# A change to a kernel

A Trainium2 kernel in Tile for eight cores. Each change is traced through the code before it is run; then its result is given, and at the end why.

## The inputs

From the reference program:

~~~python
kernel_name = 'mk_sandwich_d2_jaxref_r4_d745db'
~~~

The reference program's inputs, by name, type and shape, before any split over the cores:

~~~text
L0_attn_x: bfloat16 [4, 1024, 256]
L0_attn_wq: bfloat16 [256, 256]
L0_attn_bq: bfloat16 [256]
L0_attn_wk: bfloat16 [256, 256]
L0_attn_bk: bfloat16 [256]
L0_attn_wv: bfloat16 [256, 256]
L0_attn_bv: bfloat16 [256]
L0_attn_wo: bfloat16 [256, 256]
L0_attn_bo: bfloat16 [256]
L0_ffn_sg_w: bfloat16 [512, 256]
L0_ffn_su_w: bfloat16 [512, 256]
L0_ffn_sd_w: bfloat16 [256, 512]
L0_ffn_router_w: bfloat16 [8, 256]
L0_ffn_routing_bias: bfloat16 [8]
L0_ffn_wg: bfloat16 [8, 512, 256]
L0_ffn_wu: bfloat16 [8, 512, 256]
L0_ffn_wd: bfloat16 [8, 256, 512]
L1_attn_Wq: bfloat16 [256, 256]
L1_attn_bq: bfloat16 [256]
L1_attn_Wk: bfloat16 [256, 64]
L1_attn_bk: bfloat16 [64]
L1_attn_Wv: bfloat16 [256, 64]
L1_attn_bv: bfloat16 [64]
L1_attn_Wo: bfloat16 [256, 256]
L1_attn_bo: bfloat16 [256]
L1_ffn_gate_w: bfloat16 [8, 256]
L1_ffn_W1: bfloat16 [8, 384, 256]
L1_ffn_W2: bfloat16 [8, 256, 192]
L1_ffn_Ws1: bfloat16 [768, 256]
L1_ffn_Ws2: bfloat16 [256, 384]
~~~

## The kernel

This version passes the check below. Parts that the changes do not touch are left out, as marked.

~~~python
import concourse.bass as bass
import concourse.tile as tile
from concourse import mybir
from concourse.masks import make_identity
BF = mybir.dt.bfloat16
F32 = mybir.dt.float32
ALU = mybir.AluOpType
ACT = mybir.ActivationFunctionType
AX = mybir.AxisListType
RG = [list(range(8))]
SHIFT = 160.0
def input_shard_spec():
    r8 = ("core_a", "core_b", "hbm")
    r4 = ("core_a", "core_b")
    return {
        "L0_attn_x": (None, r8, None),
        "L0_ffn_wg": (r8, None, None),
        "L0_ffn_wu": (r8, None, None),
        "L0_ffn_wd": (r8, None, None),
        "L0_ffn_sg_w": (r4, "hbm"),
        "L0_ffn_su_w": (r4, "hbm"),
        "L0_ffn_sd_w": ("hbm", r4),
# ... lines 23 to 25 left out
def kernel(tc, ins, outs):
    nc = tc.nc
    out = outs[0]
    with tc.sbuf_pool(name="cst", bufs=1) as cst, tc.sbuf_pool(name="wk", bufs=2) as wk, tc.sbuf_pool(
        name="wk3", bufs=3
    ) as wk3, tc.psum_pool(name="psc", bufs=2) as psc, tc.psum_pool(name="pgen", bufs=2) as pgen, tc.psum_pool(
        name="pacc", bufs=1
    ) as pacc, tc.psum_pool(name="pav", bufs=1) as pav:
        def ct(shape, dt, name):
            return cst.tile(shape, dt, name=name)
        with tc.manual_schedule():
            emit(tc, nc, ins, out, cst, wk, wk3, psc, pgen, pacc, pav)
def emit(tc, nc, ins, out, cst, wk, wk3, psc, pgen, pacc, pav):
    def ct(shape, dt, name):
        return cst.tile(shape, dt, name=name)
    kp = "(k p) n -> p k n"
    DMA = nc.sync.dma_start
    x0 = ct([128, 4, 256], BF, "x0")
    wkv = ct([128, 2, 512], BF, "wkv")
    bkvr = ct([1, 512], BF, "bkvr")
    bqr = ct([1, 256], BF, "bqr")
    bor = ct([1, 256], BF, "bor")
# ... lines 48 to 53 left out
    row = "(o n) -> o n"
# ... lines 55 to 58 left out
    sgu = ct([128, 3, 128], BF, "sgu")
    wg = ct([128, 4, 256], BF, "wg")
    wu = ct([128, 4, 256], BF, "wu")
    wd = ct([128, 2, 512], BF, "wd")
# ... lines 63 to 95 left out
    ident = ct([128, 128], BF, "ident")
    make_identity(nc, ident[:])
    ones = ct([1, 512], BF, "ones")
# ... lines 99 to 109 left out
    wo0f = ct([128, 2, 256], F32, "wo0f")
    wq1 = ct([128, 2, 4, 4, 32], BF, "wq1")
    wk1 = ct([128, 2, 4, 32], BF, "wk1")
    def gen(dt=F32, n=512):
        return pgen.tile([128, n], dt, name="gen")
    def sct():
        return psc.tile([128, 1024], F32, name="sc")
    def transp(dst, src, np_=128):
        nc.tensor.transpose(dst, src, ident[0:np_, 0:np_])
    def copy(act, o, s):
        if act:
            nc.scalar.copy(o, s)
        else:
            nc.vector.tensor_copy(o, s)
    def stats(src):
        st = wk3.tile([128, 6], F32, name="st")
        mv = wk3.tile([128, 2], F32, name="mv")
        ve = wk3.tile([128, 1], F32, name="ve")
        rs = wk3.tile([128, 1], F32, name="rs")
        nc.vector.bn_stats(st[:], src)
        nc.vector.bn_aggr(mv[:], st[:])
        nc.gpsimd.tensor_scalar(ve[:], mv[:, 1:2], 1e-5, 1.0, ALU.add, ALU.mult)
        nc.gpsimd.tensor_tensor(rs[:], ve[:], nhalf[:], ALU.pow)
        return mv, rs
    def ln_tile(dst, src, mv, rs):
        nc.vector.tensor_scalar(dst, src, mv[:, 0:1], rs[:], ALU.subtract, ALU.mult)
    def drain(g):
        for _ in g:
            pass
    def seq(*gs):
        for g in gs:
            yield from g
    def weave(main, side, ratio):
        acc = 0.0
        live = True
        for _ in main:
            acc += ratio
            while live and acc >= 1:
                acc -= 1
                live = next(side, "end") != "end"
            yield
        yield from side
    xT0 = ct([128, 2, 512], BF, "xT0")
    kvc = ct([128, 4, 2, 17], F32, "kvc")
    qT0 = ct([128, 2, 512], F32, "qT0")
    xn0 = [wk3.tile([128, 256], BF, name="xn") for _ in range(2)]
    ln0 = [stats(x0[:, b, :]) for b in range(3)]
    def l0_in(b):
        if b == 1:
            ln0.append(stats(x0[:, 3, :]))
        xn = wk3.tile([128, 256], BF, name="xn")
        ln_tile(xn[:], x0[:, b, :], *ln0[b])
        tp = gen(BF, 1024)
        for kk in range(2):
            transp(tp[:, kk * 128 : kk * 128 + 128], xn[:, kk * 128 : kk * 128 + 128])
        nc.scalar.copy(
            xT0[:, :, b * 128 : b * 128 + 128], tp[:, 0:256].rearrange("p (k t) -> p k t", k=2)
        )
    def l0_kv(b):
        ps = sct()
        for kk in range(2):
            nc.tensor.matmul(
                ps[:, 0:512], xT0[:, kk, b * 128 : b * 128 + 128], wkv[:, kk, :], start=kk == 0, stop=False
            )
        nc.tensor.matmul(ps[:, 0:512], ones[:, 0:128], bkvr[:], start=False, stop=True)
        kf = wk.tile([128, 256], BF, name="kf")
        vf = wk.tile([128, 2, 129], BF, name="vf")
        mn = wk.tile([128, 256], F32, name="mn")
        ex = wk.tile([128, 256], F32, name="ex")
        nc.gpsimd.memset(vf[:, :, 128:129], 1.0)
        nc.scalar.activation(mn[:], ps[:, 0:256], ACT.Relu, scale=-1.0)
        nc.scalar.activation(ex[:], mn[:], ACT.Exp, scale=-1.0)
        nc.scalar.copy(vf[:, :, 0:128], ps[:, 256:512].rearrange("p (j n) -> p j n", j=2))
        nc.vector.scalar_tensor_tensor(kf[:], ps[:, 0:256], 0.0, ex[:], ALU.max, ALU.add)
        return ps, kf, vf
    def l0_state(b, ps, kf, vf):
        for j in range(2):
            nc.tensor.matmul(
                ps[:, 512 + j * 129 : 641 + j * 129],
                kf[:, j * 128 : j * 128 + 128],
                vf[:, j, :],
                start=j == 0,
                stop=True,
                skip_group_check=True,
            )
        tm = wk.tile([128, 2, 8, 16], F32, name="tm")
        p3 = ps[:, 512:770].rearrange("p (j n) -> p j n", j=2)
        nc.vector.tensor_tensor(
            tm[:],
            p3[:, :, 0:128].rearrange("p j (h e) -> p j h e", e=16),
            mask[:].unsqueeze(1).unsqueeze(3).to_broadcast([128, 2, 8, 16]),
            ALU.mult,
        )
        nc.vector.reduce_sum(kvc[:, b, :, 0:16], tm[:].rearrange("p j h e -> p j e h"), axis=AX.X)
        nc.vector.tensor_copy(kvc[:, b, :, 16], p3[:, :, 128])
    def l0_q(j):
        ps = gen()
        js = slice(j * 128, j * 128 + 128)
        for kk in range(2):
            nc.tensor.matmul(ps[:], wq0[:, kk, js], xT0[:, kk, :], start=kk == 0, stop=False)
        nc.tensor.matmul(ps[:], bqr[:, js], ones[:], start=False, stop=True)
        mq = wk.tile([128, 512], F32, name="wb")
        eq = wk.tile([128, 512], F32, name="wb1")
        nc.scalar.activation(mq[:], ps[:], ACT.Relu, scale=-1.0)
        nc.scalar.activation(eq[:], mq[:], ACT.Exp, scale=-1.0)
        nc.vector.scalar_tensor_tensor(qT0[:, j, :], ps[:], 0.0, eq[:], ALU.max, ALU.add)
    l0_in(0)
    l0_in(1)
    held = None
    for b in range(4):
        cur = l0_kv(b)
        if b + 2 < 4:
            l0_in(b + 2)
        if held:
            l0_state(b - 1, *held)
        held = cur
    l0_state(3, *held)
    kva = ct([128, 8, 136], F32, "evl")
    with tc.collective(replica_groups=RG, shared_outs=[kva[:]], sems=1) as cc:
        (rsem,) = cc.sems
        inc = cc.remote_dma_broadcast_einops(
            kva[:], kvc[:].rearrange("p b j e -> p (b j e)"), remote_sem=rsem, repeat="R p f -> S p R f"
        )
        cc.wait_inc(rsem, inc, acquire=[kva[:]])
    mysh = ct([128, 384], BF, "mysh")
    evsh = ct([128, 8, 384], BF, "evsh")
    myw = [ct([128, 768], BF, "myw%d" % i) for i in range(4)]
    evw = [ct([128, 8, 768], BF, "evw%d" % i) for i in range(4)]
    myl = ct([128, 1280], BF, "myl")
    def gather(dst, src):
        with tc.collective(replica_groups=RG, shared_outs=[dst[:]], sems=1) as cc:
            (rsem,) = cc.sems
            inc = cc.remote_dma_broadcast_einops(dst[:], src[:], remote_sem=rsem, repeat="R p f -> S p R f")
            cc.wait_inc(rsem, inc, acquire=[dst[:]])
    def w0_share():
        ps = gen(BF, 1024)
        for a in range(3):
            transp(ps[:, a * 128 : a * 128 + 128], sgu[:, a, :])
        nc.scalar.copy(mysh[:, 0:128], ps[:, 0:128])
        nc.scalar.mul(mysh[:, 128:256], ps[:, 128:256], 0.5)
        nc.scalar.copy(mysh[:, 256:384], ps[:, 256:384])
    def w0_expert(i):
        ps = gen(BF, 1024)
        for kk in range(2):
            ks = slice(kk * 128, kk * 128 + 128)
            transp(ps[:, kk * 128 : kk * 128 + 128], wg[:, i, ks])
            transp(ps[:, 256 + kk * 128 : 384 + kk * 128], wu[:, i, ks])
            transp(ps[:, 512 + kk * 128 : 640 + kk * 128], wd[:, kk, i * 128 : i * 128 + 128])
        copy(i % 2 == 0, myw[i][:], ps[:, 0:768])
    l0_q(0)
    w0_share()
    l0_q(1)
    for i in range(4):
        w0_expert(i)
    with tc.collective(
        replica_groups=RG, shared_outs=[evsh[:]] + [e[:] for e in evw], sems=5
    ) as cc:
        incs = []
        for k, (d, s) in enumerate([(evsh, mysh)] + list(zip(evw, myw))):
# ... lines 269 to 275 left out
    rwT = ct([128, 2, 8], F32, "rwT")
    gwT = ct([128, 2, 8], F32, "gwT")
    ps = gen(BF, 1024)
    for kk in range(2):
        ks = slice(kk * 128, kk * 128 + 128)
# ... lines 281 to 283 left out
    nc.scalar.copy(gwT[:].rearrange("p k e -> p (k e)"), ps[:, 16:32])
    nc.scalar.copy(wo0f[:], wo0[:])
    xr = ct([128, 4, 256], F32, "xr")
    xT = ct([128, 2, 512], BF, "xT")
    def chain(b, src, xin, rT, lg_of, act):
        mv1, rs1 = stats(src)
        yield
        t = wk.tile([128, 256], F32, name="ct")
        nmr = wk.tile([128, 1], F32, name="nmr")
        nc.vector.scalar_tensor_tensor(t[:], src, rs1[:], xin, ALU.mult, ALU.add)
        nc.vector.scalar_tensor_tensor(nmr[:], mv1[:, 0:1], -1.0, rs1[:], ALU.mult, ALU.mult)
        mv2, rs2 = stats(t[:])
        nc.gpsimd.tensor_scalar(xr[:, b, :], t[:], 1.0, nmr[:], ALU.mult, ALU.add)
        yield
        bt = slice(b * 128, b * 128 + 128)
        if rT is None:
            xf = wk.tile([128, 256], BF, name="xfb")
            ln_tile(xf[:], t[:], mv2, rs2)
            yield
            ps = gen(BF, 1024)
            for kk in range(2):
                transp(ps[:, kk * 128 : kk * 128 + 128], xf[:, kk * 128 : kk * 128 + 128])
            copy(act, xT[:, :, bt], ps[:, 0:256].rearrange("p (k t) -> p k t", k=2))
            yield
            return
        xf = wk.tile([128, 256], F32, name="xf")
        ln_tile(xf[:], t[:], mv2, rs2)
        yield
        ps = gen()
        for kk in range(2):
            nc.tensor.transpose(ps[:, kk * 128 : kk * 128 + 128], xf[:, kk * 128 : kk * 128 + 128], identf[:])
        xTf = wk.tile([128, 2, 128], F32, name="tm")
        nc.vector.tensor_copy(xTf[:], ps[:, 0:256].rearrange("p (k t) -> p k t", k=2))
        nc.gpsimd.tensor_copy(xT[:, :, bt], xTf[:])
        yield
        ps = gen()
        for kk in range(2):
            nc.tensor.matmul(ps[:, 0:8], xTf[:, kk, :], rT[:, kk, :], start=kk == 0, stop=kk == 1)
        yield from lg_of(b, ps[:, 0:8])
    xw, wbs = {}, {}
    wts0 = [ct([128, 8], BF, "wts%d" % b) for b in range(4)]
    def bcast_w(dst, lhs, act):
        n = len(lhs)
        for q in range(0, n, 4):
# ... lines 328 to 334 left out
            yield
    def small(n, dt=F32):
        return wk.tile([128, 8], dt, name=n)
    def route0(act):
        def f(b, lp):
            lg, th, pr, pm, m8 = small("lg"), small("th8"), small("pr"), small("pm"), small("m8")
            sm = wk.tile([128, 1], F32, name="sm")
            wts = wts0[b]
            nc.vector.tensor_tensor(lg[:], lp, rb[:], ALU.add)
            nc.scalar.activation(th[:], lg[:], ACT.Tanh, scale=0.5)
            nc.vector.max(m8[:], lg[:])
            yield
            nc.vector.tensor_scalar(pr[:], th[:], 1.0, None, ALU.add)
            nc.vector.scalar_tensor_tensor(pm[:], lg[:], m8[:, 1:2], pr[:], ALU.is_ge, ALU.mult)
            nc.vector.reduce_sum(sm[:], pm[:], axis=AX.X)
            nc.vector.reciprocal(sm[:], sm[:])
            nc.vector.tensor_scalar(wts[:], pm[:], sm[:], 0.5, ALU.mult, ALU.mult)
            yield
        return f
    def scale_x(b, act):
        wb = wk.tile([128, 8, 128], BF, name="wb")
        yield from bcast_w(wb, [wts0[b][:, e : e + 1].to_broadcast([128, 128]) for e in range(8)], act)
        xw[b] = wk.tile([128, 8, 2, 128], BF, name="xw")
        for e in range(8):
            nc.gpsimd.tensor_tensor(
                xw[b][:, e, :, :],
                xT[:, :, b * 128 : b * 128 + 128],
                wb[:, e : e + 1, :].to_broadcast([128, 2, 128]),
                ALU.mult,
            )
            if e % 2:
                yield
    def route1(act):
        def f(b, lp):
            lg, pr, pm, m8, nm = small("lg"), small("pr"), small("pm"), small("m8"), small("th8")
            sm = wk.tile([128, 1], F32, name="sm")
            wts = small("wts", BF)
            nc.vector.tensor_copy(lg[:], lp)
            nc.vector.max(m8[:], lg[:])
            nc.vector.tensor_scalar(nm[:], lg[:], m8[:, 0:1], None, ALU.subtract)
            nc.scalar.activation(pr[:], nm[:], ACT.Exp)
            yield
            nc.vector.reduce_sum(sm[:], pr[:], axis=AX.X)
            nc.vector.scalar_tensor_tensor(pm[:], lg[:], m8[:, 1:2], pr[:], ALU.is_ge, ALU.mult)
            nc.vector.reciprocal(sm[:], sm[:])
            nc.vector.tensor_scalar(wts[:], pm[:], sm[:], 0.5, ALU.mult, ALU.mult)
            wr = wk.tile([128, 8, 64], BF, name="wr")
            nc.gpsimd.tensor_copy(wr[:], wts[:].unsqueeze(2).to_broadcast([128, 8, 64]))
            yield
            lhs = []
            for p in range(4):
                for k in range(2):
                    lhs.append(wts[:, 2 * p + k : 2 * p + k + 1].to_broadcast([128, 128]))
                lhs.append(wr[:, 2 * p : 2 * p + 2, :].rearrange("p a c -> p (a c)"))
            wbs[b] = wk.tile([128, 12, 128], BF, name="wb1")
            yield from bcast_w(wbs[b], lhs, act)
        return f
    def ffn(units, silu, tiles, acc):
        n = len(units)
        hs = {}
        def gu(t):
            gl, ul, sc, _ = units[t]
            w = len(gl) * 128
            ps = tiles(t)
            first = True
            for side, lst in ((0, gl), (1, ul)):
                for s, (l0, l1, r0, r1) in enumerate(lst):
                    o = ps[:, side * w + s * 128 : side * w + s * 128 + 128]
                    nc.tensor.matmul(o, l0, r0, start=first, stop=False, skip_group_check=True)
                    nc.tensor.matmul(o, l1, r1, start=False, stop=True, skip_group_check=True)
                    first = False
            aa = wk3.tile([128, 256], BF, name="aa")
            hh = wk3.tile([128, 256], BF, name="hh")
            if silu:
                nc.scalar.activation(aa[:, 0:w], ps[:, 0:w], ACT.Silu)
            else:
                th = wk3.tile([128, 256], BF, name="th")
                nc.scalar.activation(th[:, 0:w], ps[:, 0:w], ACT.Tanh, scale=0.5)
                nc.vector.scalar_tensor_tensor(aa[:, 0:w], th[:, 0:w], 1.0, ps[:, 0:w], ALU.add, ALU.mult)
            if sc is not None:
                nc.gpsimd.tensor_tensor(aa[:, 0:w], aa[:, 0:w], sc, ALU.mult)
            if silu:
                nc.vector.scalar_tensor_tensor(hh[:, 0:w], aa[:, 0:w], 2.0, ps[:, w : 2 * w], ALU.mult, ALU.mult)
            else:
                nc.vector.tensor_tensor(hh[:, 0:w], aa[:, 0:w], ps[:, w : 2 * w], ALU.mult)
            hs[t] = hh
        def down(t):
            ds = units[t][3]
            hh = hs.pop(t)
            for s, d in enumerate(ds):
                nc.tensor.matmul(
                    acc[:],
                    hh[:, s * 128 : s * 128 + 128],
                    d,
                    start=(t == 0 and s == 0),
                    stop=(t == n - 1 and s == len(ds) - 1),
                    skip_group_check=True,
                )
        gu(0)
        yield
        for t in range(1, n):
            gu(t)
            if t >= 2:
                down(t - 2)
            yield
        down(n - 2)
        yield
        down(n - 1)
    def gen_tiles(t):
        return gen()
    def mix_tiles(t):
        return gen() if t % 2 else sct()
    accs = {}
    def ffn0(b, silu, tiles):
        bt = slice(b * 128, b * 128 + 128)
        x0r = (xT[:, 0, bt], xT[:, 1, bt])
        units = []
        for ip in range(2):
            g, u, d = [], [], []
            for i in (2 * ip, 2 * ip + 1):
                g.append((evsh[:, 2 * i, 0:128], evsh[:, 2 * i + 1, 0:128]) + x0r)
                u.append((evsh[:, 2 * i, 128:256], evsh[:, 2 * i + 1, 128:256]) + x0r)
                d.append(evsh[:, 2 * i : 2 * i + 2, 256:384])
            units.append((g, u, None, d))
        for ip in range(2):
            for e in range(8):
                xe = (xw[b][:, e, 0, :], xw[b][:, e, 1, :])
                g, u, d = [], [], []
                for i in (2 * ip, 2 * ip + 1):
                    W = evw[i]
                    g.append((W[:, e, 0:128], W[:, e, 128:256]) + x0r)
                    u.append((W[:, e, 256:384], W[:, e, 384:512]) + xe)
                    d.append(W[:, e, 512:768])
                units.append((g, u, None, d))
        accs[b] = pacc.tile([128, 256], F32, name="acc")
        yield from ffn(units, silu, tiles, accs[b])
    KV = ct([128, 8, 136], F32, "KV")
    def l0_out(b, act):
        kvs = wk.tile([128, 2, 17], F32, name="kvs")
# ... lines 474 to 489 left out
            ALU.mult,
        )
        yield
        ps = sct()
        for j in range(2):
            nc.tensor.matmul(
                ps[:, j * 136 : j * 136 + 136],
                qT0[:, j, b * 128 : b * 128 + 128],
# ... lines 498 to 503 left out
        zz = wk.tile([128, 2, 8], F32, name="zz")
        z = wk.tile([128, 2, 8], F32, name="z")
# ... lines 506 to 508 left out
        att = wk.tile([128, 256], F32, name="mn")
# ... lines 510 to 516 left out
        tp = gen()
        for j in range(2):
            nc.tensor.transpose(tp[:, j * 128 : j * 128 + 128], att[:, j * 128 : j * 128 + 128], identf[:])
        aT = wk.tile([128, 256], F32, name="ex")
        copy(act, aT[:], tp[:, 0:256])
        yield
        for j in range(2):
            nc.tensor.matmul(ps[:, 512:768], aT[:, j * 128 : j * 128 + 128], wo0f[:, j, :], start=j == 0, stop=False)
        nc.tensor.matmul(ps[:, 512:768], ones[:, 0:128], bor[:], start=False, stop=True)
        yield
        yield from chain(b, ps[:, 512:768], x0[:, b, :], rwT, route0(act), act)
    bq1T = ct([128, 4], F32, "bq1T")
    bk1T = ct([128, 1], F32, "bk1T")
    s4 = ct([128, 4, 256], F32, "s4")
    kve, q1 = {}, {}
    def att_setup():
        nc.gpsimd.memset(wq1[:], 0.0)
        nc.gpsimd.memset(wk1[:], 0.0)
        for kk in range(2):
            nc.gpsimd.tensor_copy(
                wq1[:, kk, :, :, 0:16], wq1r[:, kk, :].rearrange("p (h g d) -> p g h d", h=4, g=4)
            )
            nc.gpsimd.tensor_copy(wk1[:, kk, :, 0:16], wk1r[:, kk, :].rearrange("p (h d) -> p h d", h=4))
        ps = gen(BF, 1024)
        transp(ps[:, 0:4], brq[:].rearrange("g h d -> g (h d)"), 4)
        transp(ps[:, 4:5], brk[:].rearrange("g h d -> g (h d)"), 1)
        nc.vector.tensor_copy(bq1T[:], ps[:, 0:4])
        nc.vector.tensor_copy(bk1T[:], ps[:, 4:5])
        yield
    def att_pre(b):
        bt = slice(b * 128, b * 128 + 128)
        kvm = wk.tile([128, 196], BF, name="kvm")
        kve[b] = wk.tile([128, 8, 196], BF, name="kve")
        q1[b] = wk.tile([128, 4, 128], BF, name="q1")
        nc.gpsimd.memset(kvm[:, 128:196], 1.0)
        ps = gen()
        for kk in range(2):
# ... lines 554 to 556 left out
        for kk in range(2):
# ... lines 558 to 567 left out
        ps = gen()
# ... lines 569 to 586 left out
    def att(b):
        av = avs[b] = pav.tile([128, 512], F32, name="av")
        ees = {}
        def score(t):
            c, hp = t // 2, t % 2
            ps = sct()
            for s in range(2):
                h = hp * 2 + s
                hs = slice(32 * h, 32 * h + 32)
                nc.tensor.matmul(
                    ps[:, s * 512 : s * 512 + 512],
                    kve[b][hs, c, 0:128],
                    q1[b][hs, :, :].rearrange("p g t -> p (g t)"),
                    start=True,
                    stop=True,
                )
            ees[t] = wk3.tile([128, 2, 4, 128], BF, name="ee")
            nc.scalar.activation(ees[t][:].rearrange("p s g t -> p (s g t)"), ps[:], ACT.Exp, scale=0.25)
        def value(t):
            c, hp = t // 2, t % 2
            ee = ees.pop(t)
            for s in range(2):
                h = hp * 2 + s
                for g in range(4):
                    o = (g * 4 + h) * 17
                    nc.tensor.matmul(
                        av[:, o : o + 17],
                        ee[:, s, g, :],
                        kve[b][:, c, 128 + 17 * h : 145 + 17 * h],
                        start=(t == 0 and s == 0 and g == 0),
                        stop=(c == 7),
                        skip_group_check=True,
                    )
        score(0)
        for t in range(16):
            if t < 15:
                score(t + 1)
            if t:
                value(t - 1)
            yield
        value(15)
        av = avs[b]
        a3 = av[:, 0:272].rearrange("p (n e) -> p n e", e=17)
        rc = wk.tile([128, 16], F32, name="rc")
        nc.vector.reciprocal(rc[:], a3[:, :, 16])
        at = ats[b] = wk.tile([128, 256], BF, name="att")
        nc.vector.tensor_tensor(
            at[:].rearrange("p (n e) -> p n e", e=16),
            a3[:, :, 0:16],
            rc[:].unsqueeze(2).to_broadcast([128, 16, 16]),
            ALU.mult,
        )
    def att_post(b, act):
        at = ats[b]
        tp = gen(BF, 1024)
        for j in range(2):
            transp(tp[:, j * 128 : j * 128 + 128], at[:, j * 128 : j * 128 + 128])
        aT = wk.tile([128, 256], BF, name="aT")
        copy(act, aT[:], tp[:, 0:256])
        yield
        po = gen()
        for j in range(2):
            nc.tensor.matmul(po[:, 0:256], aT[:, j * 128 : j * 128 + 128], wo1[:, j, :], start=j == 0, stop=j == 1)
        nc.vector.tensor_tensor(s4[:, b, :], po[:, 0:256], bo1[:], ALU.add)
        yield
        yield from chain(b, s4[:, b, :], xr[:, b, :], gwT, route1(act), act)
    evl = ct([128, 8, 1280], BF, "evl")
    w1 = ct([128, 3, 256], BF, "wg")
    w2 = ct([128, 2, 256], BF, "wu")
    ws1 = ct([128, 6, 256], BF, "ws1")
    ws2 = ct([128, 2, 384], BF, "wd")
# ... lines 658 to 668 left out
    def l1_weights():
        ps = gen(BF, 1024)
        for kk in range(2):
# ... lines 672 to 675 left out
            transp(ps[:, tb : tb + 128], w1[:, 1, ks])
            transp(ps[:, 256 + o : 384 + o], w1[:, 2, ks])
        nc.scalar.copy(myl[:, 0:256], ps[:, 0:256])
        yt = ps[:, 512:768].rearrange("p (k c) -> p k c", k=2)
        y2 = ps[:, 256:512].rearrange("p (k c) -> p k c", k=2)
        d0 = myl[:, 256:512].rearrange("p (k c) -> p k c", k=2)
        nc.scalar.copy(myl[:, 512:640].rearrange("p (k c) -> p k c", k=2), yt[:, :, 0:64])
        nc.scalar.copy(d0[:, :, 0:64], yt[:, :, 64:128])
# ... lines 684 to 686 left out
        ps = gen(BF, 1024)
        for hh in range(2):
# ... lines 689 to 693 left out
        for kk in range(2):
# ... lines 695 to 701 left out
        ps = gen(BF, 1024)
        for hh in range(2):
# ... lines 704 to 706 left out
        yield
    def l1_tails():
        for p in range(4):
            nc.gpsimd.tensor_copy(w2t[0:64, p, :], evl[0:64, 2 * p, 1024:1280])
            nc.gpsimd.tensor_copy(w2t[64:128, p, :], evl[64:128, 2 * p + 1, 1024:1280])
            nc.gpsimd.tensor_copy(tails[:, p // 2, p % 2, :, :], evl[:, :, 512 + p * 64 : 576 + p * 64])
            yield
    def ffn1(b, silu, tiles):
        bt = slice(b * 128, b * 128 + 128)
        xr0 = (xT[:, 0, bt], xT[:, 1, bt])
        wb = wbs[b]
        subs = []
        for m in range(3):
            ms = slice(m * 128, m * 128 + 128)
            gs = slice(384 + m * 128, 512 + m * 128)
            subs.append(((s1T[:, 0, gs], s1T[:, 1, gs]) + xr0, (s1T[:, 0, ms], s1T[:, 1, ms]) + xr0, s2T[:, m, :]))
        for p in range(4):
            for t in range(2):
                e = 2 * p + t
                subs.append(
                    (
                        (evl[:, e, 256:384], evl[:, e, 384:512]) + xr0,
                        (evl[:, e, 0:128], evl[:, e, 128:256]) + xr0,
                        evl[:, e, 768:1024],
                    )
                )
            pr = slice(2 * p, 2 * p + 2)
            subs.append(
                (
                    tuple(tails[:, 1, kk, pr, :].rearrange("p a c -> p (a c)") for kk in range(2)) + xr0,
                    tuple(tails[:, 0, kk, pr, :].rearrange("p a c -> p (a c)") for kk in range(2)) + xr0,
                    w2t[:, p, :],
                )
            )
        parts = [(0, 2), (2, 3)] + [(k, k + 2) for k in range(3, 15, 2)]
        units = []
        for a, z in parts:
            sc = None if a < 3 else wb[:, a - 3 : z - 3, :].rearrange("p a t -> p (a t)")
            s = subs[a:z]
            units.append(([k[0] for k in s], [k[1] for k in s], sc, [k[2] for k in s]))
        accs[b] = pacc.tile([128, 256], F32, name="acc")
        yield from ffn(units, silu, tiles, accs[b])
    def out_post(b):
        acc = accs[b]
        mv, rs = stats(acc[:])
        yield
        ys = wk.tile([128, 256], F32, name="ct")
        ob = wk.tile([128, 256], BF, name="ob")
        oall = ct([128, 8, 256], BF, "KV")
        ln_tile(ys[:], acc[:], mv, rs)
        nc.vector.tensor_tensor(ob[:], ys[:], xr[:, b, :], ALU.add)
        gather(oall, ob)
        yield
        DMA(out=out[b, :, :].rearrange("(r p) f -> p r f", p=128), in_=oall[:])
    def post0(b, act):
        yield from chain(b, accs[b][:], xr[:, b, :], None, None, act)
        yield from att_pre(b)
    l1_loads()
    drain(seq(l0_out(0, True), scale_x(0, True)))
    drain(
        weave(
            ffn0(0, True, gen_tiles),
            seq(l0_out(1, True), scale_x(1, True), att_setup(), l0_out(2, True), l0_out(3, True)),
            2.5,
        )
    )
    drain(weave(ffn0(1, True, mix_tiles), seq(post0(0, True), scale_x(2, True), l1_weights()), 1.0))
    drain(weave(att(0), weave(ffn0(2, False, gen_tiles), seq(post0(1, False), scale_x(3, False), l1_tails()), 1.0), 1.2))
    drain(weave(att(1), weave(ffn0(3, False, gen_tiles), seq(post0(2, False), att_post(0, False)), 1.0), 1.2))
    drain(weave(att(2), seq(weave(ffn1(0, False, gen_tiles), seq(post0(3, False), att_post(1, False)), 2.0), out_post(0)), 1.0))
    drain(
        weave(
            att(3),
            seq(
                weave(ffn1(1, False, gen_tiles), att_post(2, False), 2.0),
                out_post(1),
                ffn1(2, False, gen_tiles),
            ),
            1.0,
        )
    )
    drain(seq(weave(att_post(3, True), out_post(2), 0.5), ffn1(3, True, mix_tiles), out_post(3)))
~~~

## The check

Each version is built for the chip and then run in the instruction-level simulator with its race detector on. The run must end, and the outputs must be finite and agree with the reference within bounds. A version can fail by a data race, a semaphore race, a deadlock, NaN or inf, wrong values, a read of memory that it has not written, or a refusal by the build. The simulator fills memory that was never written with NaN and refuses most reads of bytes that still belong to an earlier tile. Tile gives a tile its slot at its first write; tiles of one tag take their slots in the order in which the code first writes them, while other ready work may be reordered; a deadlock over slots is found when the kernel is built.

## Change 1, to the kernel above

~~~diff
--- before.py
+++ after.py
@@ -28,14 +28,14 @@
     out = outs[0]
     with tc.sbuf_pool(name="cst", bufs=1) as cst, tc.sbuf_pool(name="wk", bufs=2) as wk, tc.sbuf_pool(
         name="wk3", bufs=3
-    ) as wk3, tc.psum_pool(name="psc", bufs=2) as psc, tc.psum_pool(name="pgen", bufs=2) as pgen, tc.psum_pool(
+    ) as wk3, tc.sbuf_pool(name="wk8", bufs=7) as wk8, tc.psum_pool(name="psc", bufs=1) as psc, tc.psum_pool(name="pgen", bufs=2) as pgen, tc.psum_pool(
         name="pacc", bufs=1
     ) as pacc, tc.psum_pool(name="pav", bufs=1) as pav:
         def ct(shape, dt, name):
             return cst.tile(shape, dt, name=name)
         with tc.manual_schedule():
-            emit(tc, nc, ins, out, cst, wk, wk3, psc, pgen, pacc, pav)
-def emit(tc, nc, ins, out, cst, wk, wk3, psc, pgen, pacc, pav):
+            emit(tc, nc, ins, out, cst, wk, wk3, wk8, psc, pgen, pacc, pav)
+def emit(tc, nc, ins, out, cst, wk, wk3, wk8, psc, pgen, pacc, pav):
     def ct(shape, dt, name):
         return cst.tile(shape, dt, name=name)
     kp = "(k p) n -> p k n"
@@ -112,8 +112,10 @@
     wk1 = ct([128, 2, 4, 32], BF, "wk1")
     def gen(dt=F32, n=512):
         return pgen.tile([128, n], dt, name="gen")
-    def sct():
-        return psc.tile([128, 1024], F32, name="sc")
+    big = psc.tile([128, 4, 512], F32, name="sc")
+    def hop(n):
+        for _ in range(n):
+            yield
     def transp(dst, src, np_=128):
         nc.tensor.transpose(dst, src, ident[0:np_, 0:np_])
     def copy(act, o, s):
@@ -122,10 +124,10 @@
         else:
             nc.vector.tensor_copy(o, s)
     def stats(src):
-        st = wk3.tile([128, 6], F32, name="st")
-        mv = wk3.tile([128, 2], F32, name="mv")
-        ve = wk3.tile([128, 1], F32, name="ve")
-        rs = wk3.tile([128, 1], F32, name="rs")
+        st = wk8.tile([128, 6], F32, name="st")
+        mv = wk8.tile([128, 2], F32, name="mv")
+        ve = wk8.tile([128, 1], F32, name="ve")
+        rs = wk8.tile([128, 1], F32, name="rs")
         nc.vector.bn_stats(st[:], src)
         nc.vector.bn_aggr(mv[:], st[:])
         nc.gpsimd.tensor_scalar(ve[:], mv[:, 1:2], 1e-5, 1.0, ALU.add, ALU.mult)
@@ -139,61 +141,70 @@
     def seq(*gs):
         for g in gs:
             yield from g
-    def weave(main, side, ratio):
-        acc = 0.0
-        live = True
+    def par(main, *sides):
+        acc = [0.0] * len(sides)
+        live = [True] * len(sides)
         for _ in main:
-            acc += ratio
-            while live and acc >= 1:
-                acc -= 1
-                live = next(side, "end") != "end"
-            yield
-        yield from side
+            for k, (g, rate) in enumerate(sides):
+                acc[k] += rate
+                while live[k] and acc[k] >= 1:
+                    acc[k] -= 1
+                    live[k] = next(g, "end") != "end"
+            yield
+        gs = [g for (g, _), l in zip(sides, live) if l]
+        while gs:
+            gs = [g for g in gs if next(g, "end") != "end"]
+            yield
+    warm = gen()
+    for k in range(30):
+        nc.tensor.matmul(warm[:, 0:128], ident[:], ident[:], start=True, stop=True)
     xT0 = ct([128, 2, 512], BF, "xT0")
     kvc = ct([128, 4, 2, 17], F32, "kvc")
     qT0 = ct([128, 2, 512], F32, "qT0")
-    xn0 = [wk3.tile([128, 256], BF, name="xn") for _ in range(2)]
-    ln0 = [stats(x0[:, b, :]) for b in range(3)]
+    ln0 = [stats(x0[:, b, :]) for b in range(4)]
     def l0_in(b):
-        if b == 1:
-            ln0.append(stats(x0[:, 3, :]))
         xn = wk3.tile([128, 256], BF, name="xn")
         ln_tile(xn[:], x0[:, b, :], *ln0[b])
         tp = gen(BF, 1024)
         for kk in range(2):
             transp(tp[:, kk * 128 : kk * 128 + 128], xn[:, kk * 128 : kk * 128 + 128])
-        nc.scalar.copy(
-            xT0[:, :, b * 128 : b * 128 + 128], tp[:, 0:256].rearrange("p (k t) -> p k t", k=2)
-        )
-    def l0_kv(b):
-        ps = sct()
-        for kk in range(2):
-            nc.tensor.matmul(
-                ps[:, 0:512], xT0[:, kk, b * 128 : b * 128 + 128], wkv[:, kk, :], start=kk == 0, stop=False
-            )
-        nc.tensor.matmul(ps[:, 0:512], ones[:, 0:128], bkvr[:], start=False, stop=True)
-        kf = wk.tile([128, 256], BF, name="kf")
-        vf = wk.tile([128, 2, 129], BF, name="vf")
-        mn = wk.tile([128, 256], F32, name="mn")
-        ex = wk.tile([128, 256], F32, name="ex")
-        nc.gpsimd.memset(vf[:, :, 128:129], 1.0)
-        nc.scalar.activation(mn[:], ps[:, 0:256], ACT.Relu, scale=-1.0)
+        copy(
+            b % 2,
+            xT0[:, :, b * 128 : b * 128 + 128],
+            tp[:, 0:256].rearrange("p (k t) -> p k t", k=2),
+        )
+    def l0_kv(p):
+        for i in range(2):
+            b = 2 * p + i
+            for kk in range(2):
+                nc.tensor.matmul(
+                    big[:, b, :], xT0[:, kk, b * 128 : b * 128 + 128], wkv[:, kk, :], start=kk == 0, stop=False
+                )
+            nc.tensor.matmul(big[:, b, :], ones[:, 0:128], bkvr[:], start=False, stop=True)
+        bs = slice(2 * p, 2 * p + 2)
+        kf = wk.tile([128, 2, 256], BF, name="kf")
+        vf = wk.tile([128, 2, 2, 129], BF, name="vf")
+        mn = wk.tile([128, 2, 256], F32, name="wb")
+        ex = wk.tile([128, 2, 256], F32, name="wb1")
+        nc.gpsimd.memset(vf[:, :, :, 128:129], 1.0)
+        nc.scalar.activation(mn[:], big[:, bs, 0:256], ACT.Relu, scale=-1.0)
         nc.scalar.activation(ex[:], mn[:], ACT.Exp, scale=-1.0)
-        nc.scalar.copy(vf[:, :, 0:128], ps[:, 256:512].rearrange("p (j n) -> p j n", j=2))
-        nc.vector.scalar_tensor_tensor(kf[:], ps[:, 0:256], 0.0, ex[:], ALU.max, ALU.add)
-        return ps, kf, vf
-    def l0_state(b, ps, kf, vf):
+        nc.scalar.copy(vf[:, :, :, 0:128], big[:, bs, 256:512].rearrange("p b (j n) -> p b j n", j=2))
+        nc.vector.scalar_tensor_tensor(kf[:], big[:, bs, 0:256], 0.0, ex[:], ALU.max, ALU.add)
+        return kf, vf
+    def l0_state(b, kf, vf):
+        ps = gen()
         for j in range(2):
             nc.tensor.matmul(
-                ps[:, 512 + j * 129 : 641 + j * 129],
-                kf[:, j * 128 : j * 128 + 128],
-                vf[:, j, :],
+                ps[:, j * 129 : j * 129 + 129],
+                kf[:, b % 2, j * 128 : j * 128 + 128],
+                vf[:, b % 2, j, :],
                 start=j == 0,
                 stop=True,
                 skip_group_check=True,
             )
         tm = wk.tile([128, 2, 8, 16], F32, name="tm")
-        p3 = ps[:, 512:770].rearrange("p (j n) -> p j n", j=2)
+        p3 = ps[:, 0:258].rearrange("p (j n) -> p j n", j=2)
         nc.vector.tensor_tensor(
             tm[:],
             p3[:, :, 0:128].rearrange("p j (h e) -> p j h e", e=16),
@@ -202,6 +213,25 @@
         )
         nc.vector.reduce_sum(kvc[:, b, :, 0:16], tm[:].rearrange("p j h e -> p j e h"), axis=AX.X)
         nc.vector.tensor_copy(kvc[:, b, :, 16], p3[:, :, 128])
+    mysh = ct([128, 384], BF, "mysh")
+    evsh = ct([128, 8, 384], BF, "evsh")
+    myw = [ct([128, 768], BF, "myw%d" % i) for i in range(4)]
+    evw = [ct([128, 8, 768], BF, "evw%d" % i) for i in range(4)]
+    myl = ct([128, 1280], BF, "myl")
+    def w0_share():
+        ps = pacc.tile([128, 1024], BF, name="acc")
+        for k, a in enumerate((0, 2, 1)):
+            transp(ps[:, k * 128 : k * 128 + 128], sgu[:, a, :])
+        nc.scalar.copy(mysh[:, 0:256], ps[:, 0:256])
+        nc.scalar.mul(mysh[:, 256:384], ps[:, 256:384], 0.5)
+    def w0_expert(i):
+        ps = (pav if i % 2 == 0 else pacc).tile([128, 1024], BF, name="av" if i % 2 == 0 else "acc")
+        for kk in range(2):
+            ks = slice(kk * 128, kk * 128 + 128)
+            transp(ps[:, kk * 128 : kk * 128 + 128], wg[:, i, ks])
+            transp(ps[:, 256 + kk * 128 : 384 + kk * 128], wu[:, i, ks])
+            transp(ps[:, 512 + kk * 128 : 640 + kk * 128], wd[:, kk, i * 128 : i * 128 + 128])
+        copy(i % 2 == 0, myw[i][:], ps[:, 0:768])
     def l0_q(j):
         ps = gen()
         js = slice(j * 128, j * 128 + 128)
@@ -215,15 +245,16 @@
         nc.vector.scalar_tensor_tensor(qT0[:, j, :], ps[:], 0.0, eq[:], ALU.max, ALU.add)
     l0_in(0)
     l0_in(1)
-    held = None
-    for b in range(4):
-        cur = l0_kv(b)
-        if b + 2 < 4:
-            l0_in(b + 2)
-        if held:
-            l0_state(b - 1, *held)
-        held = cur
-    l0_state(3, *held)
+    l0_in(2)
+    l0_in(3)
+    kv0 = l0_kv(0)
+    kv1 = l0_kv(1)
+    w0_share()
+    l0_state(0, *kv0)
+    l0_state(1, *kv0)
+    w0_expert(0)
+    l0_state(2, *kv1)
+    l0_state(3, *kv1)
     kva = ct([128, 8, 136], F32, "evl")
     with tc.collective(replica_groups=RG, shared_outs=[kva[:]], sems=1) as cc:
         (rsem,) = cc.sems
@@ -231,36 +262,16 @@
             kva[:], kvc[:].rearrange("p b j e -> p (b j e)"), remote_sem=rsem, repeat="R p f -> S p R f"
         )
         cc.wait_inc(rsem, inc, acquire=[kva[:]])
-    mysh = ct([128, 384], BF, "mysh")
-    evsh = ct([128, 8, 384], BF, "evsh")
-    myw = [ct([128, 768], BF, "myw%d" % i) for i in range(4)]
-    evw = [ct([128, 8, 768], BF, "evw%d" % i) for i in range(4)]
-    myl = ct([128, 1280], BF, "myl")
     def gather(dst, src):
         with tc.collective(replica_groups=RG, shared_outs=[dst[:]], sems=1) as cc:
             (rsem,) = cc.sems
             inc = cc.remote_dma_broadcast_einops(dst[:], src[:], remote_sem=rsem, repeat="R p f -> S p R f")
             cc.wait_inc(rsem, inc, acquire=[dst[:]])
-    def w0_share():
-        ps = gen(BF, 1024)
-        for a in range(3):
-            transp(ps[:, a * 128 : a * 128 + 128], sgu[:, a, :])
-        nc.scalar.copy(mysh[:, 0:128], ps[:, 0:128])
-        nc.scalar.mul(mysh[:, 128:256], ps[:, 128:256], 0.5)
-        nc.scalar.copy(mysh[:, 256:384], ps[:, 256:384])
-    def w0_expert(i):
-        ps = gen(BF, 1024)
-        for kk in range(2):
-            ks = slice(kk * 128, kk * 128 + 128)
-            transp(ps[:, kk * 128 : kk * 128 + 128], wg[:, i, ks])
-            transp(ps[:, 256 + kk * 128 : 384 + kk * 128], wu[:, i, ks])
-            transp(ps[:, 512 + kk * 128 : 640 + kk * 128], wd[:, kk, i * 128 : i * 128 + 128])
-        copy(i % 2 == 0, myw[i][:], ps[:, 0:768])
     l0_q(0)
-    w0_share()
+    w0_expert(1)
     l0_q(1)
-    for i in range(4):
-        w0_expert(i)
+    w0_expert(2)
+    w0_expert(3)
     with tc.collective(
         replica_groups=RG, shared_outs=[evsh[:]] + [e[:] for e in evw], sems=5
     ) as cc:
@@ -285,37 +296,37 @@
     nc.scalar.copy(wo0f[:], wo0[:])
     xr = ct([128, 4, 256], F32, "xr")
     xT = ct([128, 2, 512], BF, "xT")
-    def chain(b, src, xin, rT, lg_of, act):
+    def chain(b, src, xin, rT, lg_of, act, lag):
         mv1, rs1 = stats(src)
-        yield
+        yield from hop(lag)
         t = wk.tile([128, 256], F32, name="ct")
         nmr = wk.tile([128, 1], F32, name="nmr")
         nc.vector.scalar_tensor_tensor(t[:], src, rs1[:], xin, ALU.mult, ALU.add)
         nc.vector.scalar_tensor_tensor(nmr[:], mv1[:, 0:1], -1.0, rs1[:], ALU.mult, ALU.mult)
         mv2, rs2 = stats(t[:])
         nc.gpsimd.tensor_scalar(xr[:, b, :], t[:], 1.0, nmr[:], ALU.mult, ALU.add)
-        yield
+        yield from hop(lag)
         bt = slice(b * 128, b * 128 + 128)
         if rT is None:
             xf = wk.tile([128, 256], BF, name="xfb")
             ln_tile(xf[:], t[:], mv2, rs2)
-            yield
+            yield from hop(lag)
             ps = gen(BF, 1024)
             for kk in range(2):
                 transp(ps[:, kk * 128 : kk * 128 + 128], xf[:, kk * 128 : kk * 128 + 128])
             copy(act, xT[:, :, bt], ps[:, 0:256].rearrange("p (k t) -> p k t", k=2))
-            yield
+            yield from hop(lag)
             return
         xf = wk.tile([128, 256], F32, name="xf")
         ln_tile(xf[:], t[:], mv2, rs2)
-        yield
+        yield from hop(lag)
         ps = gen()
         for kk in range(2):
             nc.tensor.transpose(ps[:, kk * 128 : kk * 128 + 128], xf[:, kk * 128 : kk * 128 + 128], identf[:])
         xTf = wk.tile([128, 2, 128], F32, name="tm")
         nc.vector.tensor_copy(xTf[:], ps[:, 0:256].rearrange("p (k t) -> p k t", k=2))
         nc.gpsimd.tensor_copy(xT[:, :, bt], xTf[:])
-        yield
+        yield from hop(lag)
         ps = gen()
         for kk in range(2):
             nc.tensor.matmul(ps[:, 0:8], xTf[:, kk, :], rT[:, kk, :], start=kk == 0, stop=kk == 1)
@@ -335,7 +346,7 @@
             yield
     def small(n, dt=F32):
         return wk.tile([128, 8], dt, name=n)
-    def route0(act):
+    def route0(act, lag=1):
         def f(b, lp):
             lg, th, pr, pm, m8 = small("lg"), small("th8"), small("pr"), small("pm"), small("m8")
             sm = wk.tile([128, 1], F32, name="sm")
@@ -343,7 +354,7 @@
             nc.vector.tensor_tensor(lg[:], lp, rb[:], ALU.add)
             nc.scalar.activation(th[:], lg[:], ACT.Tanh, scale=0.5)
             nc.vector.max(m8[:], lg[:])
-            yield
+            yield from hop(lag)
             nc.vector.tensor_scalar(pr[:], th[:], 1.0, None, ALU.add)
             nc.vector.scalar_tensor_tensor(pm[:], lg[:], m8[:, 1:2], pr[:], ALU.is_ge, ALU.mult)
             nc.vector.reduce_sum(sm[:], pm[:], axis=AX.X)
@@ -364,7 +375,7 @@
             )
             if e % 2:
                 yield
-    def route1(act):
+    def route1(act, lag):
         def f(b, lp):
             lg, pr, pm, m8, nm = small("lg"), small("pr"), small("pm"), small("m8"), small("th8")
             sm = wk.tile([128, 1], F32, name="sm")
@@ -373,14 +384,14 @@
             nc.vector.max(m8[:], lg[:])
             nc.vector.tensor_scalar(nm[:], lg[:], m8[:, 0:1], None, ALU.subtract)
             nc.scalar.activation(pr[:], nm[:], ACT.Exp)
-            yield
+            yield from hop(lag)
             nc.vector.reduce_sum(sm[:], pr[:], axis=AX.X)
             nc.vector.scalar_tensor_tensor(pm[:], lg[:], m8[:, 1:2], pr[:], ALU.is_ge, ALU.mult)
             nc.vector.reciprocal(sm[:], sm[:])
             nc.vector.tensor_scalar(wts[:], pm[:], sm[:], 0.5, ALU.mult, ALU.mult)
             wr = wk.tile([128, 8, 64], BF, name="wr")
             nc.gpsimd.tensor_copy(wr[:], wts[:].unsqueeze(2).to_broadcast([128, 8, 64]))
-            yield
+            yield from hop(lag)
             lhs = []
             for p in range(4):
                 for k in range(2):
@@ -404,7 +415,7 @@
                     nc.tensor.matmul(o, l1, r1, start=False, stop=True, skip_group_check=True)
                     first = False
             aa = wk3.tile([128, 256], BF, name="aa")
-            hh = wk3.tile([128, 256], BF, name="hh")
+            hh = wk8.tile([128, 256], BF, name="hh")
             if silu:
                 nc.scalar.activation(aa[:, 0:w], ps[:, 0:w], ACT.Silu)
             else:
@@ -430,20 +441,23 @@
                     stop=(t == n - 1 and s == len(ds) - 1),
                     skip_group_check=True,
                 )
-        gu(0)
-        yield
-        for t in range(1, n):
+        done = 0
+        for t in range(n):
             gu(t)
-            if t >= 2:
-                down(t - 2)
-            yield
-        down(n - 2)
-        yield
-        down(n - 1)
+            if t >= min(5, n - 2):
+                for _ in range(2):
+                    if done < t - 1:
+                        down(done)
+                        done += 1
+            yield
+        while done < n:
+            down(done)
+            done += 1
+            yield
     def gen_tiles(t):
         return gen()
     def mix_tiles(t):
-        return gen() if t % 2 else sct()
+        return big[:, t // 2 % 4, :] if t % 2 else gen()
     accs = {}
     def ffn0(b, silu, tiles):
         bt = slice(b * 128, b * 128 + 128)
@@ -453,8 +467,8 @@
             g, u, d = [], [], []
             for i in (2 * ip, 2 * ip + 1):
                 g.append((evsh[:, 2 * i, 0:128], evsh[:, 2 * i + 1, 0:128]) + x0r)
-                u.append((evsh[:, 2 * i, 128:256], evsh[:, 2 * i + 1, 128:256]) + x0r)
-                d.append(evsh[:, 2 * i : 2 * i + 2, 256:384])
+                u.append((evsh[:, 2 * i, 256:384], evsh[:, 2 * i + 1, 256:384]) + x0r)
+                d.append(evsh[:, 2 * i : 2 * i + 2, 128:256])
             units.append((g, u, None, d))
         for ip in range(2):
             for e in range(8):
@@ -490,7 +504,7 @@
             ALU.mult,
         )
         yield
-        ps = sct()
+        ps = big[:, b, :]
         for j in range(2):
             nc.tensor.matmul(
                 ps[:, j * 136 : j * 136 + 136],
@@ -521,10 +535,10 @@
         copy(act, aT[:], tp[:, 0:256])
         yield
         for j in range(2):
-            nc.tensor.matmul(ps[:, 512:768], aT[:, j * 128 : j * 128 + 128], wo0f[:, j, :], start=j == 0, stop=False)
-        nc.tensor.matmul(ps[:, 512:768], ones[:, 0:128], bor[:], start=False, stop=True)
-        yield
-        yield from chain(b, ps[:, 512:768], x0[:, b, :], rwT, route0(act), act)
+            nc.tensor.matmul(ps[:, 0:256], aT[:, j * 128 : j * 128 + 128], wo0f[:, j, :], start=j == 0, stop=False)
+        nc.tensor.matmul(ps[:, 0:256], ones[:, 0:128], bor[:], start=False, stop=True)
+        yield
+        yield from chain(b, ps[:, 0:256], x0[:, b, :], rwT, route0(act), act, 1)
     bq1T = ct([128, 4], F32, "bq1T")
     bk1T = ct([128, 1], F32, "bk1T")
     s4 = ct([128, 4, 256], F32, "s4")
@@ -543,7 +557,7 @@
         nc.vector.tensor_copy(bq1T[:], ps[:, 0:4])
         nc.vector.tensor_copy(bk1T[:], ps[:, 4:5])
         yield
-    def att_pre(b):
+    def att_pre(b, lag):
         bt = slice(b * 128, b * 128 + 128)
         kvm = wk.tile([128, 196], BF, name="kvm")
         kve[b] = wk.tile([128, 8, 196], BF, name="kve")
@@ -589,31 +603,30 @@
         ees = {}
         def score(t):
             c, hp = t // 2, t % 2
-            ps = sct()
-            for s in range(2):
-                h = hp * 2 + s
+            ps = big[:, 2 * hp : 2 * hp + 2, :]
+            for h in range(4):
                 hs = slice(32 * h, 32 * h + 32)
                 nc.tensor.matmul(
-                    ps[:, s * 512 : s * 512 + 512],
+                    ps[:, h // 2, h % 2 * 256 : h % 2 * 256 + 256],
                     kve[b][hs, c, 0:128],
-                    q1[b][hs, :, :].rearrange("p g t -> p (g t)"),
+                    q1[b][hs, 2 * hp : 2 * hp + 2, :].rearrange("p g t -> p (g t)"),
                     start=True,
                     stop=True,
+                    skip_group_check=True,
                 )
-            ees[t] = wk3.tile([128, 2, 4, 128], BF, name="ee")
-            nc.scalar.activation(ees[t][:].rearrange("p s g t -> p (s g t)"), ps[:], ACT.Exp, scale=0.25)
+            ees[t] = wk3.tile([128, 4, 2, 128], BF, name="ee")
+            nc.scalar.activation(ees[t][:].rearrange("p h g t -> p (h g t)"), ps.rearrange("p a b -> p (a b)"), ACT.Exp, scale=0.25)
         def value(t):
             c, hp = t // 2, t % 2
             ee = ees.pop(t)
-            for s in range(2):
-                h = hp * 2 + s
-                for g in range(4):
-                    o = (g * 4 + h) * 17
+            for h in range(4):
+                for gi in range(2):
+                    o = ((2 * hp + gi) * 4 + h) * 17
                     nc.tensor.matmul(
                         av[:, o : o + 17],
-                        ee[:, s, g, :],
+                        ee[:, h, gi, :],
                         kve[b][:, c, 128 + 17 * h : 145 + 17 * h],
-                        start=(t == 0 and s == 0 and g == 0),
+                        start=(t == 0 and h == 0 and gi == 0),
                         stop=(c == 7),
                         skip_group_check=True,
                     )
@@ -636,20 +649,21 @@
             rc[:].unsqueeze(2).to_broadcast([128, 16, 16]),
             ALU.mult,
         )
-    def att_post(b, act):
+    def att_post(b, act, lag):
+        yield from hop(lag)
         at = ats[b]
         tp = gen(BF, 1024)
         for j in range(2):
             transp(tp[:, j * 128 : j * 128 + 128], at[:, j * 128 : j * 128 + 128])
         aT = wk.tile([128, 256], BF, name="aT")
         copy(act, aT[:], tp[:, 0:256])
-        yield
+        yield from hop(lag)
         po = gen()
         for j in range(2):
             nc.tensor.matmul(po[:, 0:256], aT[:, j * 128 : j * 128 + 128], wo1[:, j, :], start=j == 0, stop=j == 1)
         nc.vector.tensor_tensor(s4[:, b, :], po[:, 0:256], bo1[:], ALU.add)
         yield
-        yield from chain(b, s4[:, b, :], xr[:, b, :], gwT, route1(act), act)
+        yield from chain(b, s4[:, b, :], xr[:, b, :], gwT, route1(act, lag), act, lag)
     evl = ct([128, 8, 1280], BF, "evl")
     w1 = ct([128, 3, 256], BF, "wg")
     w2 = ct([128, 2, 256], BF, "wu")
@@ -676,7 +690,7 @@
             transp(ps[:, tb : tb + 128], w1[:, 1, ks])
             transp(ps[:, 256 + o : 384 + o], w1[:, 2, ks])
         nc.scalar.copy(myl[:, 0:256], ps[:, 0:256])
-        yt = ps[:, 512:768].rearrange("p (k c) -> p k c", k=2)
+        yt = ps[:, 0:256].rearrange("p (k c) -> p k c", k=2)
         y2 = ps[:, 256:512].rearrange("p (k c) -> p k c", k=2)
         d0 = myl[:, 256:512].rearrange("p (k c) -> p k c", k=2)
         nc.scalar.copy(myl[:, 512:640].rearrange("p (k c) -> p k c", k=2), yt[:, :, 0:64])
@@ -758,31 +772,39 @@
         gather(oall, ob)
         yield
         DMA(out=out[b, :, :].rearrange("(r p) f -> p r f", p=128), in_=oall[:])
-    def post0(b, act):
-        yield from chain(b, accs[b][:], xr[:, b, :], None, None, act)
-        yield from att_pre(b)
+    def post0(b, act, lag):
+        yield from hop(lag - 1)
+        yield from chain(b, accs[b][:], xr[:, b, :], None, None, act, lag)
+        yield from att_pre(b, lag)
     l1_loads()
-    drain(seq(l0_out(0, True), scale_x(0, True)))
+    drain(par(l0_out(0, True), (l0_out(1, True), 1)))
+    drain(scale_x(0, True))
     drain(
-        weave(
+        par(
             ffn0(0, True, gen_tiles),
-            seq(l0_out(1, True), scale_x(1, True), att_setup(), l0_out(2, True), l0_out(3, True)),
-            2.5,
+            (seq(par(l0_out(2, True), (l0_out(3, True), 1)), att_setup(), scale_x(1, True)), 1),
         )
     )
-    drain(weave(ffn0(1, True, mix_tiles), seq(post0(0, True), scale_x(2, True), l1_weights()), 1.0))
-    drain(weave(att(0), weave(ffn0(2, False, gen_tiles), seq(post0(1, False), scale_x(3, False), l1_tails()), 1.0), 1.2))
-    drain(weave(att(1), weave(ffn0(3, False, gen_tiles), seq(post0(2, False), att_post(0, False)), 1.0), 1.2))
-    drain(weave(att(2), seq(weave(ffn1(0, False, gen_tiles), seq(post0(3, False), att_post(1, False)), 2.0), out_post(0)), 1.0))
+    drain(par(ffn0(1, True, mix_tiles), (post0(0, True, 1), 1), (scale_x(2, True), 0.5), (l1_weights(), 0.4)))
     drain(
-        weave(
-            att(3),
-            seq(
-                weave(ffn1(1, False, gen_tiles), att_post(2, False), 2.0),
-                out_post(1),
-                ffn1(2, False, gen_tiles),
-            ),
-            1.0,
+        par(
+            att(0),
+            (ffn0(2, False, gen_tiles), 1.2),
+            (post0(1, False, 2), 1),
+            (scale_x(3, False), 0.5),
+            (l1_tails(), 0.25),
         )
     )
-    drain(seq(weave(att_post(3, True), out_post(2), 0.5), ffn1(3, True, mix_tiles), out_post(3)))
+    drain(par(att(1), (ffn0(3, False, gen_tiles), 1.2), (post0(2, False, 2), 1), (att_post(0, False, 2), 1.3)))
+    drain(
+        par(
+            att(2),
+            (post0(3, False, 2), 1),
+            (att_post(1, False, 2), 1.3),
+            (seq(ffn1(0, False, gen_tiles), out_post(0)), 0.7),
+        )
+    )
+    drain(par(att(3), (att_post(2, False, 2), 1.3), (seq(ffn1(1, False, gen_tiles), out_post(1)), 0.7)))
+    drain(par(att_post(3, True, 1), (ffn1(2, False, gen_tiles), 0.7)))
+    drain(par(ffn1(3, True, mix_tiles), (out_post(2), 0.5)))
+    drain(out_post(3))
~~~

### Trace

1. The hunks, in order.
- Pools: `wk8` (bufs=7) is new; `psc` drops to bufs=1.
- `sct()` is replaced by one tile `big` [128,4,512] F32; `hop` is added.
- `stats` tags move to `wk8`; `weave` becomes `par`; a 30-matmul `warm` tile is added.
- `xn0` is removed; `l0_in`, `l0_kv` and `l0_state` work on `big` banks, batch pairs and `gen()`.
- `w0_share` and `w0_expert` move earlier, onto `pacc`/`pav`, with slice order (0,2,1).
- `chain` and `route*` take `lag`; `hh` moves to `wk8` and the downs are delayed.
- `mix_tiles` and `l0_out` use `big` banks; `ffn0` indices into `evsh` change.
- `score`/`value` take four heads by two groups per step; `ee` is [128,4,2,128].
- `att_post` takes `lag`; in `l1_weights`, `yt` moves from `ps[:, 512:768]` to `ps[:, 0:256]`.
- The closing schedule is rewritten.

2. PSUM space. `big` is 4·512·4 = 8192 bytes, four banks. `pgen` adds two, `pacc` one, `pav` one: eight banks of 2 KiB, exactly 16 KiB. The BF [128,1024] tiles on `pacc`/`pav` are 2048 bytes, one bank each. It fits.

3. SBUF space. `hh` grows from 3·512 to 7·512 bytes; `kf` and `vf` add about 1 KiB each; the stats tags are small. `mn`/`ex` of `l0_kv` take the `wb`/`wb1` tags, whose slots already hold 2 KiB tiles. Growth is small.

4. `l0_kv(0)` writes banks 0 and 1, each a group closed by the `bkvr` matmul. `mn` reads `big[:, 0:2, 0:256]`, and `kf` reads the same with `ex`. `l0_state(b)` uses `kf[:, b % 2, ...]` from kv0 for b=0,1 and kv1 for b=2,3. Indices agree. `kf` has two slots for two tiles.

5. Does the new `mysh` order match its reader? Transposes run `(0, 2, 1)`, so columns 128:256 hold slice 2 and 256:384 hold slice 1, scaled by 0.5. Before, the scaled slice 1 was at 128:256 and was read as `u`. Now `u` reads 256:384 and `d` reads 128:256. Closed by those two changed lines.

6. Could the `hh` slots deadlock? For n=9 and n=18 the threshold `min(5, n - 2)` is 5. Trips 0..4 leave five live `hh`; t=5 makes six, then downs 0 and 1 leave four; t=6 makes five, then downs 2 and 3 leave three. The peak is six of seven.

7. Is the single `acc` slot released in time? In the `att(0)` group, `post0(1, False, 2)` passes one hop, runs `stats` at step 2, and reads `src` for `t` at step 4, in trip 4. `ffn0(2)` at 1.2 has then run t=0..3, and its first `down` is at t=5, in a later trip. In `par(ffn1(3...), (out_post(2), 0.5))`, `out_post` steps at trips 2 and 4 of the main; its second step runs `ln_tile` on `acc`, before the down in trip 6. Both readers precede the next first write.

8. `mix_tiles` on odd t cycles `big[:, t // 2 % 4, :]`: t=1 bank 0, t=3 bank 1, t=9 bank 0 again. Reuse of a bank follows the earlier unit's ACT and DVE readers, and those waits come from Tile's access tracking on `big`. In `l0_out`, `ps = big[:, b, :]` gives each b its own bank; the 0:256 projection overwrites the earlier product after it has passed through `att`. Some readers in `l0_out` are left out, so nothing is rested on them.

9. `score(t)`: hp=0 takes banks 0,1 and hp=1 takes banks 2,3. Head h writes `ps[:, h // 2, h % 2 * 256 ...]`, so h=0 (partitions 0-31) and h=1 (32-63) write halves of the same bank from different row tiles. Question: is that a bank conflict? The Trainium skill's PSUM page says different row tiles cannot access one PSUM bank at the same time and leaves the ordering to software; before, heads 0 and 1 had separate banks. The suspicion stands as possible: whether the two actually overlap, and whether the detector counts them, does not follow from the printed code. Their bytes are disjoint. Each `start=True` clears bits, not data, so values survive if the matmuls run in turn.

10. Attention indices. `ee[:, h, gi, :]` goes to `o = ((2 * hp + gi) * 4 + h) * 17`, matching the former `(g * 4 + h) * 17` with g = 2hp+gi. For t=0, 1 and 15, all 16 column groups are covered per chunk over the two hp values, and only the first matmul clears the bank. At hp=1 of chunk 0 the bits of its columns are clear, so they overwrite. Correct.

11. `l1_weights`. The printed writes are `transp(ps[:, tb : tb + 128], w1[:, 1, ks])` and `transp(ps[:, 256 + o : 384 + o], w1[:, 2, ks])`; the definition of `tb` is left out and the diff does not touch it. The old code read three regions: 0:256 into `myl[:, 0:256]`, 256:512 as `y2`, and 512:768 as `yt`. Does moving `yt` to 0:256 match a moved write? The diff changes no transpose in this function, so 512:768 holds what it held before. The printed reads now take 0:256 twice.

12. Following `yt`: `myl[:, 512:640]` gets `yt[:, :, 0:64]` and `d0[:, :, 0:64]` gets `yt[:, :, 64:128]`. Both formerly held the slice at 512:768; now they repeat the slice already copied to `myl[:, 0:256]`. The region is written before it is read, so the values are finite, but they belong to another matrix.

13. Consumers: `ffn1` reads `evl[:, e, 256:384]` and `evl[:, e, 384:512]` as the gate weights, and `tails` comes from `evl[:, :, 512 + p * 64 : 576 + p * 64]`. No other printed line rewrites those columns of `myl`. Every expert's gate and tail in layer 1 is therefore computed with the wrong weights, and `out_post` normalises that sum straight into the output.

14. The rest of the schedule. `wbs` has two slots: `wbs[2]` takes the slot of `wbs[0]` after the `ffn1(0)` group is drained, and `wbs[3]` that of `wbs[1]` after the `att(3)` group. `xw[3]` is built after `ffn0(1)` is drained. `warm` reads only `ident`.

15. Weighing: the shared bank of step 9 is possible but not settled by the code. The wrong `yt` slice of steps 11 to 13 is met on every schedule, with no dependency on timing and no NaN. The forecast is finite outputs that miss the reference.

Verdict before the run: it gives wrong values (chance of passing: 4 in 100).

### Result

The version failed with a data race.

~~~text
concourse.bass_interp.WorkerRaceCondition: Worker process crashed during simulation: 1 (exit code 1), 2 (exit code 1), 3 (exit code 1), 4 (exit code 1), 5 (exit code 1), 6 (exit code 1), 7 (exit code 1), 8 (exit code 1)
Worker 1 raised bass_rust.PsumBankConflict: PSUM bank conflict (core 0): PE WRITE(sc_191) and the earlier PE WRITE(sc_191) both use PSUM bank 0, partitions 0-31, and nothing orders them: the earlier instruction is PE instruction #1096 and engine PE is only synchronized with PE instructions through #1082. PSUM collision: two Tensor Engine matmuls from different row tiles (stationary operands at SBUF partitions 0 and 32, tiling mode 32x128) write the same PSUM bank quadrant (partitions 0-127 and 0-127) without ordering. The PE array runs different row tiles of one tiling mode concurrently; on tr [cut]
Prior Instruction I-1438 :  PE Matmult out=[dt.float32@sc_191_set:[[2048, 128], [1, 256]]] in=[dt.bfloat16@q1_1171_set:[[512, 32], [1, 256]], dt.bfloat16@kve_1170_set:[[1568, 32], [1, 128]]] start_tensor_calc=True stop_tensor_calc=True tile_size=(32, 128) tile_position=(0, 0) ldweights=False  layer=timed_kernel
Current Instruction I-1439 :  PE Matmult out=[dt.float32@sc_191_set+256:[[2048, 128], [1, 256]]] in=[dt.bfloat16@q1_1171_set+16384:[[512, 32], [1, 256]], dt.bfloat16@kve_1170_set+50176:[[1568, 32], [1, 128]]] start_tensor_calc=True stop_tensor_calc=True tile_size=(32, 128) tile_position=(32, 0) ldweights=False  layer=timed_kernel
Prior Instruction Traceback:
File "kernel.py", line 37, in kernel
emit(tc, nc, ins, out, cst, wk, wk3, wk8, psc, pgen, pacc, pav)
File "kernel.py", line 789, in emit
drain(
File "kernel.py", line 139, in drain
for _ in g:
File "kernel.py", line 147, in par
~~~

## Trying a fix

Step 9: I-1438 (head 0, row tile 0) and I-1439 (head 1, row tile 32, offset 256) share bank 0 of `sc_191`. Tile adds only queue order between these two, so here each head gets its own bank. Steps 11 to 13: `yt` needs columns 512:768. The message is cut.

~~~diff
--- before.py
+++ after.py
@@ -604,9 +604,9 @@
         def score(t):
             c, hp = t // 2, t % 2
-            ps = big[:, 2 * hp : 2 * hp + 2, :]
+            ps = big[:, :, 256 * hp : 256 * hp + 256]
             for h in range(4):
                 hs = slice(32 * h, 32 * h + 32)
                 nc.tensor.matmul(
-                    ps[:, h // 2, h % 2 * 256 : h % 2 * 256 + 256],
+                    ps[:, h, :],
                     kve[b][hs, c, 0:128],
                     q1[b][hs, 2 * hp : 2 * hp + 2, :].rearrange("p g t -> p (g t)"),
@@ -616,5 +616,5 @@
                 )
             ees[t] = wk3.tile([128, 4, 2, 128], BF, name="ee")
-            nc.scalar.activation(ees[t][:].rearrange("p h g t -> p (h g t)"), ps.rearrange("p a b -> p (a b)"), ACT.Exp, scale=0.25)
+            nc.scalar.activation(ees[t][:].rearrange("p h g t -> p h (g t)"), ps, ACT.Exp, scale=0.25)
         def value(t):
             c, hp = t // 2, t % 2
@@ -691,5 +691,5 @@
             transp(ps[:, 256 + o : 384 + o], w1[:, 2, ks])
         nc.scalar.copy(myl[:, 0:256], ps[:, 0:256])
-        yt = ps[:, 0:256].rearrange("p (k c) -> p k c", k=2)
+        yt = ps[:, 512:768].rearrange("p (k c) -> p k c", k=2)
         y2 = ps[:, 256:512].rearrange("p (k c) -> p k c", k=2)
         d0 = myl[:, 256:512].rearrange("p (k c) -> p k c", k=2)
~~~

Head h now always writes bank h, so the four heads' row tiles never share a bank, and `ee` keeps the layout that `value` reads. Successive scores use opposite halves of the same banks, so Tile must hold the next write until the `Exp` read ends; that costs overlap but forms no cycle. PSUM stays at eight banks. Restoring `yt` removes the wrong weights. What remains is a later fault that the early stop hid, above all in `att_pre`, partly left out. Chance of passing: 84 in 100.

The patched version passed the check.

The run confirms that the two mended places together are enough for this check; no run tested the `yt` hunk alone, and the patched version was not run on a chip. The patch cures the collision in `score`. It gives up the overlap of one step's score matmuls with the previous step's `Exp`, which the alternating bank pairs allowed. Bank `2 * hp + s` per head, two heads a step, would keep that overlap but drop the four-head step.

## Why change 1 failed

The deciding rule is on the Trainium skill's PSUM page: matmuls from different row tiles of one tiling mode must not write one bank quadrant unordered, and disjoint columns do not help. The starting kernel had the same 32-row slices; `s * 512` gave the two heads separate banks, and a slot was rewritten only after its Exp had read it.

For the second fault, a reader of a packed PSUM tile must name the columns that its own transposes wrote.

A chip would be harmed by the first: the PSUM page measured error 1004 from 4 fp32 columns up, and each score matmul writes 256.

The trace in hindsight. Step 9 found the pair and the rule, then stopped: "does not follow from the printed code". That nothing orders the two, so that they may overlap, does follow; only the detector's part does not. The four matmuls are consecutive, nothing waits between them, and the skill's TensorE page has such tiles start about 4 ns apart. That matmuls complete in program order does not lift the bank rule. The clause "values survive if the matmuls run in turn" is true as a conditional, but no line makes them run in turn. Step 15 therefore ranked an unordered pair as merely possible and put wrong values first, although the comparison comes only after the run.

The second fault, `yt` in steps 11 to 13, is mended in the patched version, which reads `ps[:, 512:768]` again. The lines that set `tb` are left out, so that 512:768 are the right columns rests on the starting kernel, which reads them and passes. The effect of the `yt` hunk alone was not run. Step 13 does not say how much of the weights is wrong: in the printed lines `yt` feeds only columns 0:64 of each `d0` half and `myl[:, 512:640]`, so part of the gate weights and the tails in `tails[:, 0]`, which `ffn1` passes as the second (`ul`) operand.

Step 6 took n=9, but `parts` in `ffn1` has 2 + 6 = 8 units. The threshold is still 5 and the peak still six of seven.

To carry over. When a change repacks K=32 matmuls at different partition offsets into shared PSUM banks, list row tile and bank for each one; two row tiles of one tiling mode in one bank quadrant with no wait or explicit drain between them collide even on disjoint columns.
